# A change to a kernel

A Trainium2 kernel in Tile for eight cores. Each change is traced through the code before it is run; then its result is given, and at the end why.

## The inputs

The reference program's inputs, by name, type and shape, before any split over the cores:

~~~text
L0_attn_x: bfloat16 [8, 1024, 256]
L0_attn_W_kv_down: bfloat16 [256, 128]
L0_attn_W_k_up: bfloat16 [128, 256]
L0_attn_W_v_up: bfloat16 [128, 256]
L0_attn_W_q: bfloat16 [256, 256]
L0_attn_W_q_rope: bfloat16 [256, 32]
L0_attn_W_k_rope: bfloat16 [128, 32]
L0_attn_W_o: bfloat16 [256, 256]
L0_ffn_wqkv: bfloat16 [2, 256, 1536]
L0_ffn_q_scale: bfloat16 [2, 64]
L0_ffn_k_scale: bfloat16 [2, 64]
L0_ffn_wo: bfloat16 [2, 512, 256]
L0_ffn_ln_g: bfloat16 [2, 256]
L0_ffn_ln_b: bfloat16 [2, 256]
L0_ffn_w1: bfloat16 [2, 256, 1364]
L0_ffn_b1: bfloat16 [2, 1364]
L0_ffn_w2: bfloat16 [2, 682, 256]
L0_ffn_b2: bfloat16 [2, 256]
~~~

## The kernel

This version passes the check below. Parts that the changes do not touch are left out, as marked.

~~~python
import math
from contextlib import ExitStack
import numpy as np
import ml_dtypes
from concourse import mybir
import concourse.bass as bass
from concourse.libnrt import logical_to_physical_core_id, get_dma_mask_from_physical, PhysicalAddress
BF = mybir.dt.bfloat16
F32 = mybir.dt.float32
I32 = mybir.dt.int32
A = mybir.ActivationFunctionType
O = mybir.AluOpType
AX = mybir.AxisListType
PSUM = bass.MemoryType.PSUM
NBLK, W, D = 8, 1024, 256
NC_ = 4
C = 256
HT = 114
HID = 682
LNS = 40
S1S = 1.0 / math.sqrt(48.0)
NEGBIG = -3.0e38
SAFE_BOUND = 60.0
LNSET = "natural_log_exp_and_others"
NOSYNC = mybir.DependencyInfo(mybir.DependencyClass.NoSync, mybir.DependencyReason.DATA)
def input_shard_spec():
    return {"L0_attn_x": (("core_a", "core_b", "hbm"), None, None)}
def _bf(a):
    return np.ascontiguousarray(a.astype(ml_dtypes.bfloat16))
CM_ID, CM_SH, CM_CA, CM_EB, CM_QE, CM_RE, CM_S4, CM_N = 0, 128, 256, 384, 512, 544, 576, 704
def _consts():
# ... lines 32 to 39 left out
    base = (half + 0.4 * 64) / (1.4 * 64)
    sc = base[:, None] ** ((t[None, :] - W // 2) / 64.0)
    c, s = np.cos(fr), np.sin(fr)
    xp = np.stack([c * sc, s * sc, c / sc, s / sc], 1)
    xp = np.concatenate([xp] * 4, 0)
    cm = np.zeros((128, CM_N), np.float64)
# ... lines 46 to 55 left out
    cm[0, CM_S4:CM_S4 + 128] = 1.0
    return _bf(rope), _bf(xp), _bf(cm)
class Clock:
    def __init__(self):
        self.clk = dict.fromkeys(("pe", "act", "dve", "pool"), 0.0)
        self.t, self.used, self.held, self.free = 0.0, set(), [], {}
        self.keys, self.when = [], {}
    def begin(self, t):
        self.t, self.used, self.held, self.keys, self.start = t, set(), [], [], t
    def op(self, e, cost):
        self.clk[e] = max(self.clk[e], self.t) + cost
        self.used.add(e)
    def slot(self, tag, n):
        i = self.free.setdefault((tag, "n"), 0)
        self.free[tag, "n"] = i + 1
        k = (tag, i % n)
        self.t = max(self.t, self.free.get(k, 0.0))
        self.held.append(k)
    def end(self, y):
        last = max([self.clk[e] for e in self.used] + [self.t])
        for k in self.held:
            self.free[k] = last
        if y == 0 or y == "proj":
            r = max(self.clk["pe"] if "pe" in self.used else 0.0, self.t)
        elif isinstance(y, float):
            r = max(last, self.start + y)
        else:
            r = last + 0.3
        for k in self.keys:
            self.when[k] = max(r, last)
        return r
    def add(self, k):
        self.keys.append(k)
        self.when[k] = self.t
    def __contains__(self, k):
        return k in self.when
    def clear(self):
        self.when.clear()
class Eng:
    RATE = {"pe": (1300.0, 0.0), "act": (1200.0, 0.1), "dve": (1300.0, 0.06), "pool": (550.0, 0.06)}
    def __init__(self, eng, key, ck):
        self.eng, self.key, self.ck = eng, key, ck
    def __getattr__(self, name):
        f = getattr(self.eng, name)
        if name in ("dma_start", "preload_act_table_set"):
            return f
        def call(*a, **k):
            o = k["out"] if "out" in k else a[0]
            n = 1
            for d in o.shape[1:]:
                n *= d
            rate, fix = Eng.RATE[self.key]
            self.ck.op(self.key, n / rate + fix)
            return f(*a, **k)
        return call
class Act:
    def __init__(self, tc, sc):
        self.tc, self.sc = tc, sc
        self.reset()
    def reset(self):
        self.head, self.seg, self.pending = None, [], False
    def rec(self, r):
        ins = r.ins
        if self.pending and self.seg:
            for i in self.seg:
                self.tc.add_manual_dep(ins, i.name, NOSYNC, reason="act order")
            self.head, self.seg, self.pending = ins, [ins], False
        else:
            self.pending = False
            if self.head is not None:
                self.tc.add_manual_dep(ins, self.head.name, NOSYNC, reason="act order")
            self.seg.append(ins)
        return r
    def fence(self):
        self.pending = True
    def act(self, *a, **k):
        return self.rec(self.sc.activation(*a, **k))
    def copy(self, *a, **k):
        return self.sc.copy(*a, **k)
def kernel(tc, ins, outs):
    nc = tc.nc
    DONE = ck = Clock()
    v, g, sc, pe = (Eng(e, k, ck) for e, k in ((nc.vector, "dve"), (nc.gpsimd, "pool"), (nc.scalar, "act"), (nc.tensor, "pe")))
    sy = nc.sync
    act = Act(tc, sc)
    out = outs[0]
    pid = nc.partition_id()
# ... lines 143 to 147 left out
    pool = lambda name, bufs, **k: es.enter_context(tc.tile_pool(name=name, bufs=bufs, **k))
    cst = pool("cst", 1)
    psS = pool("psS", 2, space=PSUM)
    psM = pool("psM", 4, space=PSUM)
    def mm(shape=(128, 512), dt=F32, nm="mm"):
        ck.slot("mm", 4)
        return psM.tile(list(shape), dt, name=nm, tag="mm")
    wk = pool("wk", 1, reuse_waits="tile")
    w2p = pool("w2p", 2, reuse_waits="tile")
    w3p = pool("w3p", 4, reuse_waits="tile")
    pp1 = pool("pp1", 8, reuse_waits="tile")
    pp2 = pool("pp2", 6, reuse_waits="tile")
    X = cst.tile([128, NBLK, D], BF, name="X")
    xr = ins["L0_attn_x"][0].rearrange("(b p) d -> p b d", p=128)
    cm = cst.tile([128, CM_N], BF, name="cm")
    wkd = cst.tile([128, 2, 128], BF, name="wkd")
    wqr = cst.tile([128, 2, 64], BF, name="wqr")
    wkr = cst.tile([128, 64], BF, name="wkr")
    wq = cst.tile([128, 2, 256], BF, name="wq")
    wku = cst.tile([128, 256], BF, name="wku")
    rope = [pp2.tile([128, 2, 512], BF, name=f"rope{h}", tag="pt2") for h in range(2)]
    wvu = cst.tile([128, 256], BF, name="wvu")
    qsr = cst.tile([1, 4, 64], BF, name="qsr")
    xp = cst.tile([128, 4, W], BF, name="xp")
    wo0 = cst.tile([128, 2, 256], BF, name="wo_s1")
    b1r = [w2p.tile([128, 6, C], BF, name=f"b1r{l}", tag="u") for l in range(2)]
    b1r = [t[0:1].rearrange("p a b -> p (a b)") for t in b1r]
    b2r = cst.tile([1, 2, 256], BF, name="b2r")
    lgb = cst.tile([4, 256], BF, name="lgb")
    wst, LW = [], [{}, {}]
    wkv_r = [ins["L0_ffn_wqkv"][l].rearrange("(k p) c -> p k c", p=128) for l in range(2)]
    sy.dma_start(out=X[:, 0:2], in_=xr[:, 0:2])
    sc.dma_start(out=cm[:], in_=cm_d[:, :])
    sy.dma_start(out=wkd[:], in_=ins["L0_attn_W_kv_down"].rearrange("(k p) c -> p k c", p=128))
    sy.dma_start(out=wku[:], in_=ins["L0_attn_W_k_up"][:, :])
# ... lines 183 to 190 left out
    for l in range(1):
        wst.append(w2p.tile([128, 2, 2, 2, C], BF, name=f"wst{l}", tag="raw"))
# ... lines 193 to 195 left out
    for l in range(1, 2):
        wst.append(w2p.tile([128, 2, 2, 2, C], BF, name=f"wst{l}", tag="raw"))
    WST = wst
    wst = [t[:].rearrange("p k a b c -> p k (a b c)") for t in wst]
    for l in range(2):
        d = LW[l]
        d["wv"] = cst.tile([128, 2, 512], BF, name=f"wv{l}")
        d["wo"] = cst.tile([128, 4, 256], BF, name=f"wo{l}")
        d["w1"] = cst.tile([128, 2, 1364], BF, name=f"w1{l}")
        d["w2"] = cst.tile([HT, 6, 256], BF, name=f"w2{l}")
    def load_a(l):
        sy.dma_start(out=LW[l]["wv"][:], in_=wkv_r[l][:, :, 1024:1536])
        sy.dma_start(out=LW[l]["wo"][:], in_=ins["L0_ffn_wo"][l].rearrange("(k p) c -> p k c", p=128))
    def load_f(l):
        sy.dma_start(out=LW[l]["w1"][:], in_=ins["L0_ffn_w1"][l].rearrange("(k p) c -> p k c", p=128))
        sy.dma_start(out=LW[l]["w2"][:, 0:5], in_=ins["L0_ffn_w2"][l, 0:5 * HT].rearrange("(k p) c -> p k c", p=HT))
        sy.dma_start(out=LW[l]["w2"][0:HID - 5 * HT, 5], in_=ins["L0_ffn_w2"][l, 5 * HT:HID])
    def load_1():
        sy.dma_start(out=wo0[:], in_=ins["L0_attn_W_o"].rearrange("(k p) c -> p k c", p=128))
        sy.dma_start(out=xp[:], in_=xp_d[:, :, :])
        load_a(0)
    def load_2():
        for l in range(2):
            sy.dma_start(out=b1r[l][:, 0:1364], in_=ins["L0_ffn_b1"][l].unsqueeze(0))
        sy.dma_start(out=b2r[:].rearrange("p l c -> p (l c)"), in_=ins["L0_ffn_b2"].rearrange("l c -> (l c)").unsqueeze(0))
        sy.dma_start(out=lgb[0:2], in_=ins["L0_ffn_ln_g"][:, :])
        sy.dma_start(out=lgb[2:4], in_=ins["L0_ffn_ln_b"][:, :])
        sy.dma_start(out=WST[1][:].rearrange("p k a b c -> p k (a b c)"), in_=wkv_r[1][:, :, 0:1024])
        load_f(0)
    def ld(f, *a):
        f(*a)
        yield
    ident = cm[:, CM_ID:CM_ID + 128]
    warm = psS.tile([128, 2, 512], F32, name="warm", tag="S")
    for i in range(4):
        pe.matmul(warm[:, i % 2], lhsT=ident, rhs=cm[:, 0:512], start=True, stop=True)
    act.rec(sc.preload_act_table_set(LNSET))
    epst = cst.tile([128, 3], F32, name="epst")
    g.memset(epst[:, 0:1], 1e-5)
    g.memset(epst[:, 1:2], 0.5 * LNS * math.log(2.0))
    g.memset(epst[:, 2:3], 1e-35)
    wqp = cst.tile([128, 2, 4, 128], BF, name="wqp")
    wkp = cst.tile([128, 4, 2, 128], BF, name="wkp")
    g.memset(wkp[:], 0.0)
    g.memset(wqp[:], 0.0)
    ones = cst.tile([1, 256], BF, name="ones")
    QB = [cst.tile([128, 4, 2, C], BF, name=f"qb{i}") for i in range(2)]
    va = cst.tile([128, NBLK, 16, 17], BF, name="va")
# ... lines 244 to 248 left out
    def ln_rstd(p, mv, nb, nm):
        r = p.tile([128, nb], F32, name=f"rs{nm}", tag=f"rs{nm}")
        act.act(r[:], mv, A.Ln, bias=epst[:, 0:1])
        act.act(r[:], r[:], A.Exp, scale=-0.5)
        return r
    xT = cst.tile([128, 2, W], BF, name="xT")
    ckv = cst.tile([128, W], BF, name="ckv")
    rp = cst.tile([64, W], BF, name="rp")
    mx = cst.tile([32, 4], F32, name="mx")
    PRO = set()
    def wprep():
        for e in range(2):
            for m in range(2):
                v.tensor_copy(wkp[:, :, m, 64 * e + 16 * m:64 * e + 16 * m + 16],
                              wku[:].rearrange("p (t e m d) -> p e m t d", e=2, m=2, d=16)[:, e, m])
            for k in range(2):
                v.tensor_copy(wqp[:, k, :, 64 * e:64 * e + 32], wq[:, k].rearrange("p (t e d) -> p e t d", e=2, d=32)[:, e])
        v.tensor_scalar_mul(wqr[:, :, 32:48], wqr[:, :, 16:32], -1.0)
        v.tensor_copy(wqr[:, :, 48:64], wqr[:, :, 0:16])
        v.tensor_scalar_mul(wkr[:, 32:48], wkr[:, 16:32], -1.0)
        v.tensor_copy(wkr[:, 48:64], wkr[:, 0:16])
    def pro(b0, nb):
        n = 128 * nb
        cs = slice(128 * b0, 128 * b0 + n)
        rt = rope[b0 // 4]
        rs = slice(128 * (b0 % 4), 128 * (b0 % 4) + n)
        st = w2p.tile([128, 4, 6], F32, name="st", tag="st")
        mv = w2p.tile([128, 4, 2], F32, name="mv", tag="mv")
        for b in range(nb):
            v.bn_stats(st[:, b], X[:, b0 + b])
            v.bn_aggr(mv[:, b], st[:, b])
        r = ln_rstd(w2p, mv[:, 0:nb, 1], nb, f"a{nb}")
        xn = pp2.tile([128, 4, D], BF, name="xn", tag="pt2")
        yield
        p = mm((128, 2, 512), BF, "tp")
        for b in range(nb):
            v.tensor_scalar(xn[:, b], X[:, b0 + b], mv[:, b, 0:1], r[:, b:b + 1], O.subtract, O.mult)
            for k in range(2):
                pe.transpose(p[:, k, b * 128:(b + 1) * 128], xn[:, b, k * 128:(k + 1) * 128], ident)
        v.tensor_copy(xT[:, :, cs], p[:, :, 0:n])
        if b0 == 0:
            wprep()
        yield
        p = mm()
        for k in range(2):
            pe.matmul(p[:, 0:n], lhsT=wkd[:, k], rhs=xT[:, k, cs], start=k == 0, stop=k == 1)
        act.copy(ckv[:, cs], p[:, 0:n])
        yield
        t12 = pp2.tile([128, 2, 512], BF, name="t12", tag="pt2")
        for hf in range(2):
            rr = mm((64, 512), F32, "rr")
            for k in range(2):
                pe.matmul(rr[0:32, 0:n], lhsT=wqr[:, k, 32 * hf:32 * hf + 32], rhs=xT[:, k, cs], start=k == 0, stop=k == 1)
            pe.matmul(rr[32:64, 0:n], lhsT=wkr[:, 32 * hf:32 * hf + 32], rhs=ckv[:, cs], start=True, stop=True)
            v.tensor_mul(t12[0:64, hf, 0:n], rr[:, 0:n], rt[0:64, hf, rs])
        v.tensor_add(rp[:, cs], t12[0:64, 0, 0:n], t12[0:64, 1, 0:n])
        yield
        for b in range(b0, b0 + nb, 2):
            p = mm((128, 2, 256))
            for i in range(2):
                pe.matmul(p[:, i], lhsT=ckv[:, (b + i) * 128:(b + i + 1) * 128], rhs=wvu[:], start=True, stop=True)
            v.tensor_copy(va[:, b:b + 2, :, 0:16], p[:].rearrange("p b (h d) -> p b h d", d=16))
            yield 0
    def norms(hf4):
        cs = slice(512 * hf4, 512 * hf4 + 512)
        sqr = pp2.tile([128, 2, 512], BF, name="sqr", tag="pt2")
        g.tensor_mul(sqr[0:64, 0], rp[:, cs], rp[:, cs])
        def ssq(i, sqt):
            p = mm((32, 512), F32, "ssq")
            for t in range(2):
                pe.matmul(p[0:16], lhsT=cm[:, CM_QE + 16 * t:CM_QE + 16 * t + 16], rhs=sqt[:, t], start=t == 0, stop=False)
            pe.matmul(p[0:16], lhsT=cm[0:64, CM_RE + 16 * i:CM_RE + 16 * i + 16], rhs=sqr[0:64, 0], start=False, stop=True)
            v.tensor_reduce(mx[0:16, 2 * i + hf4:2 * i + hf4 + 1], p[0:16], AX.X, O.max)
        prev = None
        for i in (1, 0):
            sqt = pp2.tile([128, 2, 512], BF, name="sqt", tag="pt2")
# ... lines 325 to 340 left out
    flag = cst.tile([1, 1], I32, name="flag")
    def guard():
        mxb = cst.tile([16, 2], BF, name="mxb")
        v.tensor_tensor(mxb[:, 0:1], mx[0:16, 0:1], mx[0:16, 1:2], O.max)
        v.tensor_tensor(mxb[:, 1:2], mx[0:16, 2:3], mx[0:16, 3:4], O.max)
        p = mm((1, 2, 16), F32, "fl")
        for i in range(2):
            pe.matmul(p[:, i], lhsT=mxb[:, i:i + 1], rhs=ident[0:16, 0:16], start=True, stop=True)
        fr = cst.tile([1, 64], F32, name="fr")
        v.tensor_copy(fr[:, 0:32], p[:].rearrange("p a b -> p (a b)"))
        v.tensor_mul(fr[:, 32:48], fr[:, 0:16], fr[:, 16:32])
        v.tensor_reduce(fr[:, 48:49], fr[:, 32:48], AX.X, O.max)
        v.tensor_scalar_mul(fr[:, 48:49], fr[:, 48:49], (S1S / SAFE_BOUND) ** 2)
        qs2 = w2p.tile([128, C], F32, name="qs2", tag="qs2")[0:1].rearrange("p (a b) -> p a b", a=4)
        g.tensor_mul(qs2, qsr[:], qsr[:])
        v.tensor_reduce(fr[:, 49:53], qs2, AX.X, O.max)
        v.tensor_mul(fr[:, 53:55], fr[:, 49:51], fr[:, 51:53])
        v.tensor_scalar_mul(fr[:, 53:55], fr[:, 53:55], (8.0 / SAFE_BOUND) ** 2)
        v.tensor_reduce(fr[:, 55:56], fr[:, 53:55], AX.X, O.max)
        v.tensor_tensor(fr[:, 56:57], fr[:, 55:56], fr[:, 48:49], O.max)
        v.tensor_scalar(flag[:], fr[:, 56:57], 1.0, None, O.is_le)
        yield
    QS = []
    gb = cst.tile([128, 2, 4], F32, name="gb")
    b2b = cst.tile([128, 2, 256], BF, name="b2b")
    for l in range(2):
        LW[l]["wp"] = cst.tile([128, 2, 2, 2, 2, 128], BF, name=f"wp{l}")
        LW[l]["b1"] = cst.tile([128, 12], F32, name=f"b1{l}")
        QS.append(cst.tile([128, 8], F32, name=f"qs{l}"))
    def lc_w(l):
        d = LW[l]
        for k in range(2):
            for qk in range(2):
                for gr in range(2):
                    c0 = qk * 512 + gr * 256
                    v.tensor_copy(d["wp"][:, k, qk, gr].rearrange("p a (h x) -> p a h x", x=32),
                                  wst[l][:, k, c0:c0 + 256].rearrange("p (h a x) -> p a h x", a=2, x=32))
            yield
    def lc_q(l):
        qsx = wk.tile([128, 2, 2, C], BF, name="qsx", tag="aa")[0:1].rearrange("p a b c -> p (a b c)")[:, 0:512]
        qsx = qsx.rearrange("p (q f r d) -> p q f r d", q=2, f=2, r=4)
        for qk in range(2):
            g.tensor_copy(qsx[:, qk], qsr[:, 2 * qk + l].rearrange("p (h d) -> p h d", h=2).unsqueeze(2).to_broadcast((1, 2, 4, 32)))
        p = mm((128, 4), F32, "prep")
        for qk in range(2):
            for hf in range(2):
                pe.matmul(p[:, 2 * qk + hf:2 * qk + hf + 1], lhsT=qsx[:, qk, hf].rearrange("p r d -> p (r d)"),
                          rhs=ones[:, 0:1], start=True, stop=True)
        v.tensor_copy(QS[l][:, 0:4], p[:])
        v.tensor_scalar_mul(QS[l][:, 4:8], p[:], -1.0)
        yield
    def lc_b(l):
        p = mm((128, 12), F32, "prep")
        b1 = LW[l]["b1"]
        for m in range(12):
            c0 = (m // 6) * HID + (m % 6) * HT
            sz = HT if m % 6 < 5 else HID - 5 * HT
            pe.matmul(p[0:sz, m:m + 1], lhsT=b1r[l][:, c0:c0 + sz], rhs=ones[:, 0:1], start=True, stop=True)
        for m0 in (0, 6):
            z = HID - 5 * HT
            v.tensor_copy(b1[0:HT, m0:m0 + 5], p[0:HT, m0:m0 + 5])
            v.tensor_copy(b1[0:z, m0 + 5:m0 + 6], p[0:z, m0 + 5:m0 + 6])
        yield
        if l == 0:
            p = mm((128, 2, 4), BF, "prep")
            for k in range(2):
                pe.transpose(p[:, k], lgb[:, k * 128:(k + 1) * 128], ident[0:4, 0:4])
            v.tensor_copy(gb[:], p[:])
            p = mm((128, 2, 256), F32, "prep")
            pe.matmul(p[:].rearrange("p a b -> p (a b)"), lhsT=ones[:, 0:128], rhs=b2r[:].rearrange("p l c -> p (l c)"), start=True, stop=True)
            act.copy(b2b[:], p[:])
            yield
    RING = {}
    for nm, sh in (("xs", [128, 2 * C + 1]), ("vt", [128, 2, 8, 65]), ("kT", [128, 2, 2, C]), ("last", [128, 128]),
                   ("hT2", [128, 2, C]), ("res", [128, 2, 256])):
        for l in range(2):
            for i in range(2):
                t = RING[nm, l, i] = cst.tile(sh, BF, name=f"{nm}{l}{i}")
                if nm == "vt":
                    g.memset(t[:, :, :, 64:65], 1.0)
    def ring(nm, l, c):
        return RING[nm, l, c % 2]
    ka = cst.tile([128, 4, 2, W], BF, name="ka")
    Y = cst.tile([128, NBLK, D], BF, name="Y")
    X1 = X
    land = nc.dram_tensor("land", [2, 8, 128, 4 * D], BF)
    CH = [{}, {}]
    safe = [False]
    QA = {}
    def wait(*keys):
        while any(k not in DONE for k in keys):
            yield "spin"
        if keys:
            yield ("at", max(DONE.when[k] for k in keys))
    def s1q(c):
        yield from wait(*([("s1", c - 2)] if c > 1 else []))
        cs = slice(C * c, C * c + C)
        qa = QB[c % 2]
        QA[c] = qa
        for t0 in (0, 2):
            p = mm((128, 2, C), F32, "pq")
            for i in range(2):
                for k in range(2):
                    pe.matmul(p[:, i], lhsT=wqp[:, k, t0 + i], rhs=xT[:, k, cs], start=k == 0, stop=k == 1)
            act.copy(qa[0:64, t0:t0 + 2, 0], p[0:64])
            v.tensor_copy(qa[64:128, t0:t0 + 2, 1], p[64:128])
            yield 0
        for t0 in range(4):
            p = mm((128, 2, C), F32, "pk")
            for i in range(2):
                pe.matmul(p[:, i], lhsT=wkp[:, t0, i], rhs=ckv[:, cs], start=True, stop=True)
            if t0 % 2:
                act.copy(ka[:, t0, :, cs], p[:])
            else:
                v.tensor_copy(ka[:, t0, :, cs], p[:])
            yield 0
        for e in range(2):
            sy.dma_start(out=qa[64 * e + 32:64 * e + 64, :, e], in_=rp[0:32, cs].unsqueeze(1).to_broadcast((32, 4, C)))
            sy.dma_start(out=ka[64 * e + 32:64 * e + 64].rearrange("p t m n -> p (t m) n")[:, :, cs],
                         in_=rp[32:64, cs].unsqueeze(1).to_broadcast((32, 8, C)))
        DONE.add(("q", c))
        yield
    def neg_rows(M):
        nm = w2p.tile([128, 2, 4], BF, name="nm", tag="nm")
        v.tensor_scalar_mul(nm[:], M[:], -1.0)
        NM = wk.tile([128, 4, C], BF, name="NM", tag="lnt")
        v.memset(NM[:], 0.0)
        for h in range(4):
            p = mm((1, 2, 128), BF, "nt")
            for qb in range(2):
                pe.transpose(p[:, qb], nm[:, qb, h:h + 1], ident)
            v.tensor_copy(NM[0:1, h], p[:].rearrange("p a b -> p (a b)"))
        return NM
    def s1_max(c, T):
        M = w2p.tile([128, 2, 4], F32, name="M1", tag="M1")
        for qb in range(2):
            n = (2 * c + qb + 1) * 128
            for e in range(2):
                for m in range(2):
                    s = psS.tile([128, 1024], F32, name="sm", tag="S")
                    for o0 in range(0, n, 512):
                        w_ = min(512, n - o0)
                        pe.matmul(s[:, o0:o0 + w_], lhsT=QA[c][64 * e:64 * e + 64, T, e, qb * 128:qb * 128 + 128],
                                  rhs=ka[64 * e:64 * e + 64, T, m, o0:o0 + w_], start=True, stop=True)
                    t_ = pp1.tile([128, 1024], BF, name="smt", tag="pt")
                    act.copy(t_[:, 0:n], s[:, 0:n])
                    g.affine_select(out=t_[:, n - 128:n], in_=t_[:, n - 128:n], pattern=[[-1, 128]], compare_op=O.is_ge,
                                    fill=NEGBIG, base=0, channel_multiplier=1)
                    v.tensor_reduce(M[:, qb, 2 * e + m:2 * e + m + 1], t_[:, 0:n], AX.X, O.max)
        return neg_rows(M)
    def loc_max(gr, qT, kT, prev):
        M = w2p.tile([128, 2, 4], F32, name="M1", tag="M1")
        for qb in range(2):
# ... lines 494 to 499 left out
            for h in range(4):
                r0 = 32 * h
                s = psS.tile([128, 1024], F32, name="sm", tag="S")
                for i, (kt, kb, _) in enumerate(js):
                    for hf in range(2):
                        pe.matmul(s[:, 128 * i:128 * i + 128], lhsT=qT[r0:r0 + 32, gr, hf, qb * 128:qb * 128 + 128],
                                  rhs=kt[r0:r0 + 32, gr, hf, kb * 128:kb * 128 + 128], start=hf == 0, stop=hf == 1,
                                  tile_position=(r0, 0))
                t_ = pp1.tile([128, 1024], BF, name="smt", tag="pt")
                act.copy(t_[:, 0:n], s[:, 0:n])
                for i, (_, _, cur) in enumerate(js):
                    sg = -1 if cur else 1
                    ap = t_[:, 128 * i:128 * i + 128]
                    g.affine_select(out=ap, in_=ap, pattern=[[sg, 128]], compare_op=O.is_ge, fill=NEGBIG, base=0,
                                    channel_multiplier=-sg)
                v.tensor_reduce(M[:, qb, h:h + 1], t_[:, 0:n], AX.X, O.max)
        return neg_rows(M)
    s4 = cm[:, CM_S4:CM_S4 + 128]
    def s1(c):
        yield from wait(("q", c))
        qa = QA[c]
        ob = wk.tile([128, 2, 256], BF, name="ob", tag="ob")
        def scores(T, m, NM):
            P = []
            for t in range(c, -1, -1):
                ck.slot("S", 2)
                s = psS.tile([128, 2, 512], F32, name="s1", tag="S")
                pt = pp1.tile([128, 2, 512], BF, name="pt", tag="pt")
                for i in range(2):
                    kb = 2 * t + i
                    q0 = 128 if (t == c and i == 1) else 0
                    o_ = s[:, i].rearrange("p (e n) -> p e n", e=2)[:, :, q0:C]
                    pe.matmul(o_, lhsT=ka[:, T, m, kb * 128:(kb + 1) * 128], rhs=qa[:, T, :, q0:C], start=True, stop=NM is None)
                    if NM is not None:
                        for e in range(2):
                            pe.matmul(s[:, i, C * e + q0:C * e + C], lhsT=s4, rhs=NM[:, 2 * e + m, q0:C], start=False, stop=True)
                if t < c:
                    act.act(pt[:], s[:], A.Exp, scale=S1S)
                else:
                    act.act(pt[:, 0], s[:, 0], A.Exp, scale=S1S)
                    pv1 = pt[:, 1].rearrange("p (e n) -> p e n", e=2)[:, :, 128:C]
                    act.act(pv1, s[:, 1].rearrange("p (e n) -> p e n", e=2)[:, :, 128:C], A.Exp, scale=S1S)
                    for i in range(2):
                        ap = pt[:, i].rearrange("p (e n) -> p e n", e=2)[:, :, 128 * i:128 * i + 128]
                        g.affine_select(out=ap, in_=ap, pattern=[[0, 2], [1, 128]],
                                        compare_op=O.is_ge, fill=0.0, base=0, channel_multiplier=-1)
                P.insert(0, pt)
                yield 0
            return P
        def pv(T, m, P):
            o = mm((128, 2, 2, 17), F32, "o1")
            for qb in range(2):
                nk = 2 * c + qb + 1
                order = list(range(nk)) if c else list(range(nk - 1, -1, -1))
                for e in range(2):
                    for n_, kb in enumerate(order):
                        col = C * e + 128 * qb
                        pe.matmul(o[:, qb, e], lhsT=P[kb // 2][:, kb % 2, col:col + 128],
                                  rhs=va[:, kb, 4 * T + 2 * e + m], start=n_ == 0, stop=n_ == nk - 1)
            rc = w2p.tile([128, 2, 2], F32, name="rc", tag="rc")
            v.reciprocal(rc[:], o[:, :, :, 16])
            v.tensor_mul(ob[:, :, 64 * T:64 * T + 64].rearrange("p b (e m d) -> p b e m d", e=2, d=16)[:, :, :, m], o[:, :, :, 0:16],
                         rc[:].unsqueeze(3).to_broadcast((128, 2, 2, 16)))
        todo = None
        for T in range(4):
            NM = s1_max(c, T) if safe[0] else None
            for m in range(2):
                P = yield from scores(T, m, NM)
                if todo:
                    pv(*todo)
                todo = (T, m, P)
                yield 0
        yield 1.5
        pv(*todo)
        yield
        p = mm((128, 2, C), BF, "tp")
        for b in range(2):
            for k in range(2):
                pe.transpose(p[:, k, b * 128:(b + 1) * 128], ob[:, b, k * 128:(k + 1) * 128], ident)
        oT = wk.tile([128, 2, C], BF, name="oT1", tag="oT1")
# ... lines 580 to 586 left out
        st = w2p.tile([128, 2, 6], F32, name="st1", tag="st1")
        mv = w2p.tile([128, 2, 2], F32, name="mv1", tag="mv1")
        for b in range(2):
            v.bn_stats(st[:, b], X1[:, b0 + b])
            v.bn_aggr(mv[:, b], st[:, b])
        r = ln_rstd(w2p, mv[:, :, 1], 2, "b")
        for b in range(2):
            v.tensor_scalar(Y[:, b0 + b], X1[:, b0 + b], mv[:, b, 0:1], r[:, b:b + 1], O.subtract, O.mult)
        DONE.add((0, c))
        DONE.add(("s1", c))
        yield 5.0
    def attn(l, c):
        yield from wait(*([] if safe[0] else [("lcq", l)]))
        yield from wait((l, c), *([(l, c - 1, "kv")] if c else []))
        d = LW[l]
        cs = slice(C * c, C * c + C)
# ... lines 603 to 608 left out
        CH[l]["xs"] = xs
        p = mm((128, 2, C), BF, "tp")
        for b in range(2):
            for k in range(2):
                pe.transpose(p[:, k, b * 128:(b + 1) * 128], Y[:, b0 + b, k * 128:(k + 1) * 128], ident)
        act.copy(xs[:, 0:C], p[:, 0])
        act.copy(xs[:, C + 1:2 * C + 1], p[:, 1])
        hT = [xs[:, 0:C], xs[:, C:2 * C]]
        yield
        raw = w2p.tile([128, 2, 2, 2, C], BF, name="raw", tag="raw")
        TB = []
        for qk in range(2):
            T = w3p.tile([128, 2, 2, C], BF, name="tb", tag="tb")
            q_ = QS[l]
            v.tensor_scalar_mul(T[:, :, 0], xp[:, 2 * qk:2 * qk + 2, cs], q_[:, 2 * qk:2 * qk + 1])
            v.tensor_scalar_mul(T[:, 0, 1], xp[:, 2 * qk, cs], q_[:, 2 * qk + 1:2 * qk + 2])
            v.tensor_scalar_mul(T[:, 1, 1], xp[:, 2 * qk + 1, cs], q_[:, 2 * qk + 5:2 * qk + 6])
            TB.append(T)
        rb = w2p.tile([128, 2, 2, C], BF, name="rb", tag="rb")
        sqs = []
        for qk in range(2):
            for gr in range(2):
                p = mm((128, 2, C), F32, "pr")
                for hf in range(2):
                    for k in range(2):
                        pe.matmul(p[:, hf], lhsT=d["wp"][:, k, qk, gr, hf], rhs=hT[k], start=k == 0, stop=k == 1)
                if gr == 0:
                    act.copy(raw[:, qk, gr], p[:])
                else:
                    v.tensor_copy(raw[:, qk, gr], p[:])
                sq = w3p.tile([128, 2, C], BF, name="sq", tag="sq")
                g.tensor_mul(sq[:], raw[:, qk, gr], raw[:, qk, gr])
                sqs.append(sq)
                yield "proj" if qk == 1 and gr == 0 else (0 if qk * 2 + gr < 3 else None)
        for qk in range(2):
            ss = mm((128, 2, C), F32, "ss")
            for gr in (1, 0):
                for hf in range(2):
                    pe.matmul(ss[:, gr], lhsT=cm[:, CM_EB:CM_EB + 128], rhs=sqs[2 * qk + gr][:, hf], start=hf == 0, stop=hf == 1)
            lnt = wk.tile([128, 2, C], F32, name="lnt", tag="lnt")
            act.act(lnt[:], ss[:], A.Ln, scale=float(2.0 ** LNS), bias=epst[:, 2:3])
            act.act(rb[:, qk], lnt[:], A.Exp, scale=-0.5, bias=epst[:, 1:2])
            v.tensor_scalar_min(rb[:, qk], rb[:, qk], 1e12)
            yield 0
        vt = ring("vt", l, c)
        for b in range(2):
            p = mm()
            for k in range(2):
                pe.matmul(p[:], lhsT=hT[k][:, b * 128:(b + 1) * 128], rhs=d["wv"][:, k], start=k == 0, stop=k == 1)
            act.copy(vt[:, b, :, 0:64], p[:].rearrange("p (h d) -> p h d", d=64))
        yield
        qT = w2p.tile([128, 2, 2, C], BF, name="qT", tag="qT")
        kT = ring("kT", l, c)
        for qk, dst in ((0, qT), (1, kT)):
            rw = raw[:, qk]
            v.tensor_mul(rw, rw, rb[:, qk].unsqueeze(2).to_broadcast((128, 2, 2, C)))
            aa = wk.tile([128, 2, 2, C], BF, name="aa", tag="aa")
            T = TB[qk]
            v.tensor_mul(aa[:], rw, T[:, 0].unsqueeze(1).to_broadcast((128, 2, 2, C)))
            v.tensor_mul(rw, rw, T[:, 1].unsqueeze(1).to_broadcast((128, 2, 2, C)))
            for hf in range(2):
                v.tensor_add(dst[:, :, hf], aa[:, :, hf], rw[:, :, 1 - hf])
            yield
        assert c == 0 or (l, c - 1, "kv") in DONE
        prev = CH[l].get("prev")
        CH[l]["prev"] = (kT, vt)
        DONE.add((l, c, "kv"))
        on = wk.tile([128, 2, 512], BF, name="on", tag=f"on{l}")
        PT = []
        for gr in range(2):
            pts = []
            PT.append(pts)
            ck.slot("S", 2)
            ck.slot("S", 2)
            S = [psS.tile([128, 2, 512], F32, name="s2", tag="S") for _ in range(2)]
            jobs = [(kT, 0, 128, 0, 256), (kT, 128, 384, 128, 128)]
            if prev:
                jobs.insert(0, (prev[0], 128, 0, 0, 128))
            NM = loc_max(gr, qT, kT, prev) if safe[0] else None
            for kt, k0, o0, q0, n in jobs:
                for hf in range(2):
                    for pe_ in range(4):
                        r0 = 32 * pe_
                        lm = pe.matmul(S[pe_ // 2][:, pe_ % 2, o0:o0 + n], lhsT=kt[r0:r0 + 32, gr, hf, k0:k0 + 128],
                                  rhs=qT[r0:r0 + 32, gr, hf, q0:q0 + n], start=hf == 0, stop=hf == 1 and NM is None,
                                  tile_position=(r0, 0))
                if NM is not None:
                    for h in range(4):
                        lm = pe.matmul(S[h // 2][:, h % 2, o0:o0 + n], lhsT=s4, rhs=NM[:, h, q0:q0 + n], start=False, stop=True)
            for pr in range(2):
                s = S[pr]
                pt = pp2.tile([128, 2, 512], BF, name="pt2", tag="pt2")
                z = 0 if prev else 128
                act.act(pt[:, :, z:512], s[:, :, z:512], A.Exp, scale=8.0)
                pv = pt[:].rearrange("p e (i s n) -> p e i s n", s=2, n=128)
                ap = pv[:, :, :, 1]
                g.affine_select(out=ap, in_=ap, pattern=[[0, 2], [0, 2], [1, 128]], compare_op=O.is_ge, fill=0.0,
                                base=0, channel_multiplier=-1)
                if prev:
                    ap = pv[:, :, :, 0]
                    g.affine_select(out=ap, in_=ap, pattern=[[0, 2], [0, 2], [-1, 128]], compare_op=O.is_ge, fill=0.0,
                                    base=0, channel_multiplier=1)
                else:
                    ap = pv[:, :, 1, 0]
                    g.affine_select(out=ap, in_=ap, pattern=[[0, 2], [-1, 128]], compare_op=O.is_ge, fill=0.0,
                                    base=0, channel_multiplier=1)
                pts.append(pt)
            yield 0 if gr == 0 else None
        for gr in range(2):
            pts = PT[gr]
            for qb in range(2):
                o = mm((128, 4, 65), F32, "o2")
                for h in range(4):
                    pt = pts[h // 2][:, h % 2]
                    js = [(256 * qb + 128, vt[:, qb])]
                    if qb == 1:
                        js.insert(0, (256, vt[:, 0]))
                    elif prev:
                        js.insert(0, (0, prev[1][:, 1]))
                    for n_, (o0, vv) in enumerate(js):
                        om = pe.matmul(o[:, h], lhsT=pt[:, o0:o0 + 128], rhs=vv[:, 4 * gr + h], start=n_ == 0, stop=n_ == len(js) - 1)
                        if gr == 0 and qb == 0 and h == 0 and n_ == 0:
                            tc.add_manual_dep(om.ins, lm.ins.name, NOSYNC, reason="pe order")
                rc = w2p.tile([128, 4], F32, name="rc2", tag="rc2")
                v.reciprocal(rc[:], o[:, :, 64])
                v.tensor_mul(on[:, qb, 256 * gr:256 * gr + 256].rearrange("p (h d) -> p h d", d=64), o[:, :, 0:64],
                             rc[:].unsqueeze(2).to_broadcast((128, 4, 64)))
            yield 0 if gr == 0 else None
        oT = wk.tile([128, 4, C], BF, name="oT2", tag="oT2")
        p = mm((128, 4, C), BF, "tp")
        for b in range(2):
            for k in range(4):
                pe.transpose(p[:, k, b * 128:(b + 1) * 128], on[:, b, k * 128:(k + 1) * 128], ident)
        v.tensor_copy(oT[:], p[:])
        p = mm((128, 2, 256))
        for b in range(2):
            for k in range(4):
                pe.matmul(p[:, b], lhsT=oT[:, k, b * 128:(b + 1) * 128], rhs=d["wo"][:, k], start=k == 0, stop=k == 3)
        v.tensor_add(Y[:, b0:b0 + 2], p[:], Y[:, b0:b0 + 2])
        yield 2.5
        yield from wait(*([] if safe[0] else [("lcb", l)]))
        sh = mm((128, 2, 128), F32, "sh")
        for b in range(2):
            if b == 1:
                pb = Y[:, b0, 128:256]
            else:
                pb = CH[l].get("last")
            pe.matmul(sh[:, b], lhsT=cm[:, CM_SH:CM_SH + 128], rhs=Y[:, b0 + b, 128:256], start=True, stop=pb is None)
            if pb is not None:
                pe.matmul(sh[:, b], lhsT=cm[:, CM_CA:CM_CA + 128], rhs=pb, start=False, stop=True)
        if c < NC_ - 1:
            last = ring("last", l, c)
            g.tensor_copy(last[:], Y[:, b0 + 1, 128:256])
            CH[l]["last"] = last[:]
        st = w2p.tile([128, 2, 2, 6], F32, name="stf", tag="stf")
        mv = w2p.tile([128, 2, 2], F32, name="mvf", tag="mvf")
        for b in range(2):
            v.bn_stats(st[:, b, 0], Y[:, b0 + b, 0:128])
            v.bn_stats(st[:, b, 1], sh[:, b])
            v.bn_aggr(mv[:, b], st[:, b].rearrange("p a s -> p (a s)"))
        r = ln_rstd(w2p, mv[:, :, 1], 2, "f")
        xn = w2p.tile([128, 2, D], BF, name="xn2", tag="xn2")
        for b in range(2):
            v.tensor_scalar(xn[:, b, 0:128], Y[:, b0 + b, 0:128], mv[:, b, 0:1], r[:, b:b + 1], O.subtract, O.mult)
            v.tensor_scalar(xn[:, b, 128:256], sh[:, b], mv[:, b, 0:1], r[:, b:b + 1], O.subtract, O.mult)
        hT2 = ring("hT2", l, c)
        p = mm((128, 2, C), BF, "tp")
        for b in range(2):
            for k in range(2):
                pe.transpose(p[:, k, b * 128:(b + 1) * 128], xn[:, b, k * 128:(k + 1) * 128], ident)
        for k in range(2):
            v.tensor_scalar(hT2[:, k], p[:, k], gb[:, k, l:l + 1], gb[:, k, 2 + l:3 + l], O.mult, O.add)
        CH[l]["hT", c] = hT2
        res = ring("res", l, c)
        g.tensor_add(res[:], Y[:, b0:b0 + 2], b2b[:, l].unsqueeze(1).to_broadcast((128, 2, 256)))
        if l == 1:
            g.tensor_add(res[:], res[:], X1[:, b0:b0 + 2])
        CH[l]["res", c] = res[:]
        yield 4.5
    def ffn1(l, c):
        d = LW[l]
        hT2 = CH[l]["hT", c]
        u = w2p.tile([128, 6, C], BF, name="u", tag=f"u")
        for m in range(6):
            sz = HT if m < 5 else HID - 5 * HT
            p = mm((128, 2, C), F32, "pf")
            for ag in (1, 0):
                c0 = ag * HID + m * HT
                for k in range(2):
                    pe.matmul(p[0:sz, ag], lhsT=d["w1"][:, k, c0:c0 + sz], rhs=hT2[:, k], start=k == 0, stop=k == 1)
            gl = w2p.tile([128, C], BF, name="gl", tag="gl")
            act.act(gl[0:sz], p[0:sz, 1], A.Gelu, bias=d["b1"][0:sz, 6 + m:7 + m])
            v.scalar_tensor_tensor(u[0:sz, m], p[0:sz, 0], d["b1"][0:sz, m:m + 1], gl[0:sz], O.add, O.mult)
            yield 0 if m < 5 else None
        CH[l]["u", c] = u
    def ffn2(l, c):
        d = LW[l]
        b0 = 2 * c
        u = CH[l]["u", c]
        p = mm((128, 2, 256))
        for b in range(2):
            for m in range(6):
                sz = HT if m < 5 else HID - 5 * HT
                pe.matmul(p[:, b], lhsT=u[0:sz, m, b * 128:(b + 1) * 128], rhs=d["w2"][0:sz, m], start=m == 0, stop=m == 5)
        v.tensor_add((Y if l == 0 else X1)[:, b0:b0 + 2], p[:], CH[l]["res", c])
        DONE.add((l + 1, c))
        yield
    def run(*gens):
        q = [[max(ck.clk["pe"], 0.0), i, x] for i, x in enumerate(gens) if x is not None]
        while q:
            q.sort(key=lambda e: e[:2])
            e = q[0]
            ck.begin(e[0])
            y = next(e[2], "end")
            if y == "end":
                ck.end(None)
                q.pop(0)
            elif y == "spin":
                assert len(q) > 1
                e[0] = q[1][0] + 0.01
            elif isinstance(y, tuple):
                e[0] = max(e[0], y[1])
            else:
                e[0] = ck.end(y)
    def chain(*gens):
        for x in gens:
            yield from x
    def gelus(*gens):
        act.fence()
        run(*gens)
        act.fence()
        act.rec(sc.preload_act_table_set(LNSET))
    def until(gen, mark):
        while True:
            x = next(gen, "end")
            if x in (mark, "end"):
                return
            yield x
    def send(cc, ci):
        for arm in tc.SwitchCoreId([mybir.EngineType.Pool]):
            r = arm.logical % 8
            me = logical_to_physical_core_id(arm.logical, arm.node_id_4)
            if r == 0:
                if ci == 0:
                    cc.wait_entry_barrier(synchronizes=[land[:, :, :, :]])
            else:
                dst = logical_to_physical_core_id(arm.logical - r, arm.node_id_4)
                pa = PhysicalAddress.from_phys(dst, node_id=arm.node_id_4)
                cc.remote_dma(land[ci, r], X1[:, 4 * ci:4 * ci + 4].rearrange("p b d -> p (b d)"), remote_sem=cc.sems[ci],
                              pid=pa.pnc, routing_id=pa.rid, dma_engine_mask=get_dma_mask_from_physical(me, dst))
    def recv(cc):
        for arm in tc.SwitchCoreId([mybir.EngineType.Pool]):
            r = arm.logical % 8
            me = logical_to_physical_core_id(arm.logical, arm.node_id_4)
            if r == 0:
                for ci in range(2):
                    tot = sum(bin(get_dma_mask_from_physical(logical_to_physical_core_id(arm.logical + q, arm.node_id_4), me)).count("1")
                              for q in range(1, 8))
                    cc.wait_inc(cc.sems[ci], tot, acquire=[land[ci]])
    with es:
        cc = es.enter_context(tc.collective(replica_groups=[list(range(8))], shared_outs=[land[:, :, :, :]], sems=2))
        def group(*gens):
            act.fence()
            run(*gens)
            act.fence()
            act.rec(sc.preload_act_table_set(LNSET))
        run(pro(0, 2))
        run(s1q(0))
        load_1()
        def mark(k):
            DONE.add(k)
            yield
        run(chain(s1(0), s1(1), s1(2)),
            chain(pro(2, 2), s1q(1), lc_w(0), lc_q(0), mark(("lcq", 0)), ld(load_2), pro(4, 4), mark("pro"), s1q(2), lc_b(0), mark(("lcb", 0)), ld(load_a, 1), ld(load_f, 1),
                  lc_w(1), lc_q(1), lc_b(1), mark(("lcq", 1)), mark(("lcb", 1)), s1q(3)),
            chain(attn(0, 0), attn(0, 1)),
            chain(wait("pro"), norms(0), norms(1), guard()))
        ok = nc.values_load(flag[0:1, 0:1], min_val=0, max_val=1)
        with tc.If(ok > 0) as cond:
            act.reset()
            p02, p10 = attn(0, 2), attn(1, 0)
            group(chain(ffn1(0, 0), ffn2(0, 0), ffn1(0, 1), ffn2(0, 1)), until(p02, "proj"))
            run(s1(3), chain(p10, attn(1, 1)), chain(p02, attn(0, 3)))
            p12 = attn(1, 2)
            group(chain(ffn1(0, 2), ffn2(0, 2), ffn1(0, 3), ffn2(0, 3), ffn1(1, 0), ffn2(1, 0), ffn1(1, 1), ffn2(1, 1)), until(p12, "proj"))
            send(cc, 0)
            run(p12, attn(1, 3))
            group(chain(ffn1(1, 2), ffn2(1, 2), ffn1(1, 3), ffn2(1, 3)))
            send(cc, 1)
        with cond.Else():
            act.reset()
            act.rec(sc.preload_act_table_set(LNSET))
            safe[0] = True
            CH[0].clear()
            CH[1].clear()
            DONE.clear()
            sy.dma_start(out=X[:], in_=xr)
            for c in range(NC_):
                run(s1q(c))
                run(s1(c))
            for l in range(2):
                for c in range(NC_):
                    run(attn(l, c))
                    gelus(ffn1(l, c))
                    run(ffn2(l, c))
            send(cc, 0)
            send(cc, 1)
# ... lines 916 to 923 left out
~~~

## The check

Each version is built for the chip and then run in the instruction-level simulator with its race detector on. The run must end, and the outputs must be finite and agree with the reference within bounds. A version can fail by a data race, a semaphore race, a deadlock, NaN or inf, wrong values, a read of memory that it has not written, or a refusal by the build. The simulator fills memory that was never written with NaN and refuses most reads of bytes that still belong to an earlier tile. Tile gives a tile its slot at its first write; tiles of one tag take their slots in the order in which the code first writes them, while other ready work may be reordered; a deadlock over slots is found when the kernel is built.

## Change 1, to the kernel above

~~~diff
--- before.py
+++ after.py
@@ -155,8 +155,8 @@
     wk = pool("wk", 1, reuse_waits="tile")
     w2p = pool("w2p", 2, reuse_waits="tile")
     w3p = pool("w3p", 4, reuse_waits="tile")
-    pp1 = pool("pp1", 8, reuse_waits="tile")
-    pp2 = pool("pp2", 6, reuse_waits="tile")
+    pp1 = pool("pp1", 7, reuse_waits="tile")
+    pp2 = pool("pp2", 5, reuse_waits="tile")
     X = cst.tile([128, NBLK, D], BF, name="X")
     xr = ins["L0_attn_x"][0].rearrange("(b p) d -> p b d", p=128)
     cm = cst.tile([128, CM_N], BF, name="cm")
@@ -414,12 +414,12 @@
     for nm, sh in (("xs", [128, 2 * C + 1]), ("vt", [128, 2, 8, 65]), ("kT", [128, 2, 2, C]), ("last", [128, 128]),
                    ("hT2", [128, 2, C]), ("res", [128, 2, 256])):
         for l in range(2):
-            for i in range(2):
+            for i in range(3 if nm in ("hT2", "res") else 2):
                 t = RING[nm, l, i] = cst.tile(sh, BF, name=f"{nm}{l}{i}")
                 if nm == "vt":
                     g.memset(t[:, :, :, 64:65], 1.0)
     def ring(nm, l, c):
-        return RING[nm, l, c % 2]
+        return RING[nm, l, c % (3 if nm in ("hT2", "res") else 2)]
     ka = cst.tile([128, 4, 2, W], BF, name="ka")
     Y = cst.tile([128, NBLK, D], BF, name="Y")
     X1 = X
@@ -519,7 +519,7 @@
         yield from wait(("q", c))
         qa = QA[c]
         ob = wk.tile([128, 2, 256], BF, name="ob", tag="ob")
-        def scores(T, m, NM):
+        def scores(T, m, NM, old):
             P = []
             for t in range(c, -1, -1):
                 ck.slot("S", 2)
@@ -544,6 +544,9 @@
                         g.affine_select(out=ap, in_=ap, pattern=[[0, 2], [1, 128]],
                                         compare_op=O.is_ge, fill=0.0, base=0, channel_multiplier=-1)
                 P.insert(0, pt)
+                if old and t == max(c - 1, 0):
+                    yield 0
+                    pv(*old)
                 yield 0
             return P
         def pv(T, m, P):
@@ -564,9 +567,7 @@
         for T in range(4):
             NM = s1_max(c, T) if safe[0] else None
             for m in range(2):
-                P = yield from scores(T, m, NM)
-                if todo:
-                    pv(*todo)
+                P = yield from scores(T, m, NM, todo)
                 todo = (T, m, P)
                 yield 0
         yield 1.5
@@ -650,6 +651,7 @@
             act.act(rb[:, qk], lnt[:], A.Exp, scale=-0.5, bias=epst[:, 1:2])
             v.tensor_scalar_min(rb[:, qk], rb[:, qk], 1e12)
             yield 0
+        yield from wait(*([("pv", l, c - 1)] if c else []))
         vt = ring("vt", l, c)
         for b in range(2):
             p = mm()
@@ -657,6 +659,7 @@
                 pe.matmul(p[:], lhsT=hT[k][:, b * 128:(b + 1) * 128], rhs=d["wv"][:, k], start=k == 0, stop=k == 1)
             act.copy(vt[:, b, :, 0:64], p[:].rearrange("p (h d) -> p h d", d=64))
         yield
+        yield from wait(*([("sc", l, c - 1)] if c else []))
         qT = w2p.tile([128, 2, 2, C], BF, name="qT", tag="qT")
         kT = ring("kT", l, c)
         for qk, dst in ((0, qT), (1, kT)):
@@ -673,7 +676,7 @@
         prev = CH[l].get("prev")
         CH[l]["prev"] = (kT, vt)
         DONE.add((l, c, "kv"))
-        on = wk.tile([128, 2, 512], BF, name="on", tag=f"on{l}")
+        on = w2p.tile([128, 2, 512], BF, name="on", tag="on")
         PT = []
         for gr in range(2):
             pts = []
@@ -713,6 +716,8 @@
                     g.affine_select(out=ap, in_=ap, pattern=[[0, 2], [-1, 128]], compare_op=O.is_ge, fill=0.0,
                                     base=0, channel_multiplier=1)
                 pts.append(pt)
+            if gr == 1:
+                DONE.add(("sc", l, c))
             yield 0 if gr == 0 else None
         for gr in range(2):
             pts = PT[gr]
@@ -733,6 +738,8 @@
                 v.reciprocal(rc[:], o[:, :, 64])
                 v.tensor_mul(on[:, qb, 256 * gr:256 * gr + 256].rearrange("p (h d) -> p h d", d=64), o[:, :, 0:64],
                              rc[:].unsqueeze(2).to_broadcast((128, 4, 64)))
+            if gr == 1:
+                DONE.add(("pv", l, c))
             yield 0 if gr == 0 else None
         oT = wk.tile([128, 4, C], BF, name="oT2", tag="oT2")
         p = mm((128, 4, C), BF, "tp")
@@ -747,6 +754,7 @@
         v.tensor_add(Y[:, b0:b0 + 2], p[:], Y[:, b0:b0 + 2])
         yield 2.5
         yield from wait(*([] if safe[0] else [("lcb", l)]))
+        yield from wait(*([(l, c - 1, "last")] if c else []))
         sh = mm((128, 2, 128), F32, "sh")
         for b in range(2):
             if b == 1:
@@ -760,6 +768,7 @@
             last = ring("last", l, c)
             g.tensor_copy(last[:], Y[:, b0 + 1, 128:256])
             CH[l]["last"] = last[:]
+            DONE.add((l, c, "last"))
         st = w2p.tile([128, 2, 2, 6], F32, name="stf", tag="stf")
         mv = w2p.tile([128, 2, 2], F32, name="mvf", tag="mvf")
         for b in range(2):
@@ -814,9 +823,10 @@
         DONE.add((l + 1, c))
         yield
     def run(*gens):
-        q = [[max(ck.clk["pe"], 0.0), i, x] for i, x in enumerate(gens) if x is not None]
+        gens = [x if isinstance(x, tuple) else (x, 0.0) for x in gens]
+        q = [[ck.clk["pe"], i, x, b] for i, (x, b) in enumerate(gens)]
         while q:
-            q.sort(key=lambda e: e[:2])
+            q.sort(key=lambda e: (e[0] - e[3], e[1]))
             e = q[0]
             ck.begin(e[0])
             y = next(e[2], "end")
@@ -825,7 +835,7 @@
                 q.pop(0)
             elif y == "spin":
                 assert len(q) > 1
-                e[0] = q[1][0] + 0.01
+                e[0] = q[1][0] - q[1][3] + e[3] + 0.01
             elif isinstance(y, tuple):
                 e[0] = max(e[0], y[1])
             else:
@@ -878,7 +888,7 @@
         def mark(k):
             DONE.add(k)
             yield
-        run(chain(s1(0), s1(1), s1(2)),
+        run((chain(s1(0), s1(1), s1(2), s1(3)), 2.0),
             chain(pro(2, 2), s1q(1), lc_w(0), lc_q(0), mark(("lcq", 0)), ld(load_2), pro(4, 4), mark("pro"), s1q(2), lc_b(0), mark(("lcb", 0)), ld(load_a, 1), ld(load_f, 1),
                   lc_w(1), lc_q(1), lc_b(1), mark(("lcq", 1)), mark(("lcb", 1)), s1q(3)),
             chain(attn(0, 0), attn(0, 1)),
@@ -886,13 +896,12 @@
         ok = nc.values_load(flag[0:1, 0:1], min_val=0, max_val=1)
         with tc.If(ok > 0) as cond:
             act.reset()
-            p02, p10 = attn(0, 2), attn(1, 0)
-            group(chain(ffn1(0, 0), ffn2(0, 0), ffn1(0, 1), ffn2(0, 1)), until(p02, "proj"))
-            run(s1(3), chain(p10, attn(1, 1)), chain(p02, attn(0, 3)))
-            p12 = attn(1, 2)
-            group(chain(ffn1(0, 2), ffn2(0, 2), ffn1(0, 3), ffn2(0, 3), ffn1(1, 0), ffn2(1, 0), ffn1(1, 1), ffn2(1, 1)), until(p12, "proj"))
+            group(chain(ffn1(0, 0), ffn2(0, 0), ffn1(0, 1), ffn2(0, 1)))
+            run(attn(0, 2), attn(0, 3), attn(1, 0))
+            group(chain(ffn1(0, 2), ffn2(0, 2), ffn1(0, 3), ffn2(0, 3), ffn1(1, 0), ffn2(1, 0)))
+            run(attn(1, 1), attn(1, 2), attn(1, 3))
+            group(chain(ffn1(1, 1), ffn2(1, 1)))
             send(cc, 0)
-            run(p12, attn(1, 3))
             group(chain(ffn1(1, 2), ffn2(1, 2), ffn1(1, 3), ffn2(1, 3)))
             send(cc, 1)
         with cond.Else():
~~~

### Trace

1. Hunks in order.
 - `pp1` goes 8→7 and `pp2` 6→5 (tags `pt`, `pt2`; 2048 bytes a slot).
 - Rings `hT2` and `res` go from 2 to 3 tiles per layer, and `ring` uses modulo 3 for them.
 - `scores` takes `old` and calls `pv(*old)` inside its loop; the later `pv(*todo)` goes.
 - `attn` gains trace-time waits on `("pv", l, c-1)`, `("sc", l, c-1)` and `(l, c-1, "last")`, with matching `DONE.add` lines.
 - `on` moves from `wk` tags `on0`/`on1` to `w2p` tag `on`.
 - `run` accepts `(gen, bias)` pairs, sorts by time minus bias, and adjusts spins.
 - `s1(3)` joins the first run with bias 2.0.
 - In the `If` arm the `until(..., "proj")` prefixes go. `run(attn(0, 2), attn(0, 3), attn(1, 0))` and `run(attn(1, 1), attn(1, 2), attn(1, 3))` replace the old runs.

2. Space. `hT2` is 2·256·2 = 1024 bytes and `res` is 1024. One extra tile of each in two layers is +4096. `pp1` loses 2048 and `pp2` loses 2048. `on` was two tiles of 2048 and still is. The net is zero.

3. Does the third ring tile cover the deferred FFN? In the second attention run (1,1), (1,2) and (1,3) all leave `hT`/`res` alive until the later groups. Their indices are 1, 2, 0, which are distinct. Layer 0 leaves c = 2 and 3, indices 2 and 0, after c = 0 and 1 were consumed. No tile is overwritten before its reader is traced.

4. `pp1` with 7 slots, at c = 3. The old P holds 4 tiles. `t == max(c - 1, 0)` is t = 2, the second new tile, so 6 are live when `pv(*old)` is traced. The third new tile is the seventh and the fourth reuses a released slot. At c = 0 the hook fires at t = 0. Every c fires it exactly once, so no pv is lost; the last is `pv(*todo)` after `yield 1.5`.

5. Trace waits. `wait` spins until a key is in `DONE`. `("sc", l, c)`, `("pv", l, c)` and `(l, c, "last")` are each added by the attn of the previous chunk. "last" is added only for `c < NC_ - 1`, and c = 3 is never awaited. In the Else arm every attn runs to its end before the next, so no spin occurs there. `s1(3)` waits on `("q", 3)`, added by `s1q(3)`, which needs `("s1", 1)`; no cycle.

6. `run` bookkeeping. Entries are `[t, i, x, b]`, and generators are not tuples, so each becomes `(x, 0.0)`. The spin formula places the spinner 0.01 behind the next entry in biased time. This is sound.

7. First run, `pp2` at 5. `rope` holds two slots at the start, attn takes four `pt2` tiles, and `norms` takes `sqr` and `sqt`. Part of `norms` is left out, so its pressure cannot be settled here; no finding rests on it.

8. New concurrency: `run(attn(0, 2), attn(0, 3), attn(1, 0))`. Call these A, C, B. C spins on `(0, 2, "kv")`. A needs `(0,2)` and `(0,1,"kv")`; B needs `(1,0)`, which `ffn2(0, 0)` added in the group before. So A and B both start at once, from the top, and interleave.
 Suspicion: `sq = w3p.tile(..., tag="sq")` has 4 slots, and each attn writes 4 tiles before its first `ss` reads any. Two attns interleaved want 8. In the code before, `until(p02, "proj")` had already traced A's first three before B began.

9. The interleaving, by the `Clock`, with T0 = `clk["pe"]` = 0 at the run's start.
 - A's first step has four transposes (0.39) and two act copies (0.31 each), then a plain `yield` (last + 0.3), so A is due at 0.92. B shares the engines and is due at about 1.54.
 - Each projection has four 256-column matmuls: 0.79 on pe. It yields 0 or "proj" for the first three, so the next time is the pe clock.
 - A0 at 0.92 leaves pe 1.71. B0 at 1.54 leaves 2.50. A1 at 1.71 leaves 3.29. B1 at 2.50 leaves 4.08. A2 at 3.29 leaves 4.87. B2 at 4.08 leaves 5.66 (its `mm` slot is free at about 4.8). A3 at 4.87. B3 at 5.66.
 So the `sq` tiles are written in code order A0 B0 A1 B1 A2 B2 A3 B3.

10. The `ss` order. After the fourth projection the yield is `None`, so the next time is last + 0.3, and last is the pool clock. Each `g.tensor_mul` of 512 costs 512/550 + 0.06 = 0.99. A3's multiply ends at about 7.99 and B3's at 8.98, so A resumes at about 8.29 and B at 9.28. ss(A, qk=0) costs 4·0.197 = 0.79 on pe and yields 0, so A is due again at 9.08, before 9.28. Hence the traced order is ss(A,0), ss(A,1), ss(B,0). The gap 0.99 against 0.79 does not depend on where the pool clock starts, while the pool is the last engine.

11. Are these orders jointly feasible with 4 `sq` slots?
 - A0, B0, A1, B1 fill the four slots.
 - ss(A,0) reads `sqs[0]` and `sqs[1]`, that is A0 and A1, so two slots come free. The eight `pr` tiles ahead of it in tag `mm` need only the copy into `raw` and one read-out, not `sq`, so ss(A,0) can proceed.
 - A2 and B2, next in tag order, take those two slots.
 - A3 now needs a slot. The holders are B0, B1, A2, B2. B0 and B1 are released by ss(B,0). A2 is released by ss(A,1). B2 is released by ss(B,1).
 - ss(A,1) starts with `for gr in (1, 0)`, so its first matmul reads `sqs[3]`, which is A3. It cannot be the releaser.
 - ss(B,0) is ready in data, but it is a tile of tag `mm` first written after ss(A,1) in code order, so it may not be written first. ss(B,1) comes later still.
 The cycle is A3 → slot of B0 → ss(B,0) → `mm` order behind ss(A,1) → A3.

12. Could something break it? Four `mm` buffers do not help, since the block is the order of first writes and not a lack of slots. Reordering across tags is allowed, but A3 may not overtake B2 in `sq`, and even if it could, B2 is already ready once its `raw` half is copied. `raw` has two slots, enough for A and B, so B2 really is able to take the slot.

13. Remaining places. The second run is serial at its heads: attn(1,2) waits on `(1, 1, "kv")` before touching `sq`, so no eightfold demand arises there. `on` with two slots shared by A, B and C is released once its transposes run. `send(cc, 0)` follows `ffn2(1, 1)`, so blocks 0–3 of `X1` are traced complete.

14. Weighing: data, ring indices and space hold. The one fault is the `sq`/`mm` cycle in steps 8–11, met while the kernel is built and so before any simulated value. Its weakest link is the hand-run clock: ss(A,1) leads ss(B,0) by about 0.2. The forecast is a deadlock over slots.

Verdict before the run: it deadlocks (chance of passing: 17 in 100).

### Result

The version deadlocked.

~~~text
concourse.bass_interp.DeadlockException: Deadlock detected!
Tile sq_2708 (needed by I-2709, InstTensorTensor from kernel.py::109) is waiting for a slot of tag 'sq' (without tag= or offset=, a tile's tag is its name) of pool 'w3p' (bufs=4); all of that tag's slots are held by sq_2668, sq_2684, sq_2692, sq_2700.
Tile tb_2955 (needed by I-2956, InstTensorScalarPtr from kernel.py::109) is waiting for a slot of tag 'tb' (without tag= or offset=, a tile's tag is its name) of pool 'w3p' (bufs=4); all of that tag's slots are held by tb_2639, tb_2653, tb_2657, tb_2951.
Tile s2_2831 (needed by I-2833, InstMatmult from kernel.py::109) is waiting for a slot of tag 'S' of pool 'psS' (bufs=2); all of that tag's slots are held by s2_2797, s2_2798.
If the tiles on a line above must be live at the same time, raise bufs= for their tag or give some of them another tag.
Core 0, ins I-2717, InstTensorTensor from kernel.py::109 deadlocked waiting for instruction I-2709, InstTensorTensor from kernel.py::109 to start in instruction I-2717
Core 0, ins I-2728, InstMatmult from kernel.py::109 deadlocked waiting for instruction I-2709, InstTensorTensor from kernel.py::109 to complete in instruction I-2728
Core 0, ins I-2734, InstActivation from kernel.py::109 deadlocked waiting for instruction 
~~~

## Trying a fix

Steps 9 to 11 found this cycle: `sq_2708` is A3, and `sq_2668`, `sq_2684`, `sq_2692`, `sq_2700` are B0, B1, A2, B2. Interleaved layers need separate slots; layer 1 can borrow `pp1` tag `pt`, idle in these runs, without enlarging a nearly full SBUF.

~~~diff
--- before.py
+++ after.py
@@ -638,5 +638,5 @@
                 else:
                     v.tensor_copy(raw[:, qk, gr], p[:])
-                sq = w3p.tile([128, 2, C], BF, name="sq", tag="sq")
+                sq = (pp1 if l else w3p).tile([128, 2, C], BF, name="sq", tag="pt" if l else "sq")
                 g.tensor_mul(sq[:], raw[:, qk, gr], raw[:, qk, gr])
                 sqs.append(sq)
~~~

Each layer now has at least four slots for its four squares, and attentions of one layer start only after the previous chunk's `kv`, so A3 needs no release by B. A 1024-byte tile fits a 2048-byte `pt` slot, so no space is added and the trace clock stays the same. The remaining risk is a hidden second cycle: two attentions can want eight `pt2` tiles of five, though the first `pv` can release two beforehand. Chance of passing: 79 in 100.

The patched version passed the check.

The run confirms that separate slots for the two layers remove the deadlock, and that no `pt2` cycle stands behind it in this order; the patched version was not run on a chip. The patch cures the fault for the check and keeps every overlap of change 1. It gives up the separation from `smt` in the `Else` arm, where layer 1's squares share `pt` slots. The try's "need separate slots" is too strict: the message also names a larger `bufs=` for the tag as a way out, at the price of space.

## Why change 1 failed

The deciding rule is the stated one that a tag's tiles are first written in the order of the code. It holds ss(B, qk=0) behind ss(A, qk=1) in tag `mm`, although its data are ready; the message, which is cut off above, does not show that edge in its printed part. The `tb` and `S` lines look like consequences.

On a chip. The build stops while the instructions are being ordered, so no program exists and nothing reaches a chip.

The trace in hindsight. The forecast was right, by the true cause. Steps 8 to 11 decided it.

Step 9's order is right, but step 10 has false times: "A3's multiply ends at about 7.99 and B3's at 8.98". Counted from step 9's zero, the Pool starts at 0.93 and runs back to back, so the seventh multiply of 0.991 ends at about 7.86 and the eighth at 8.85. A then resumes near 8.16 and is due again at 8.95, before B at 9.15; the lead stays 0.2.

Step 12's doubt is settled: B2 did take a slot. Step 7's `norms` pressure rests on left-out lines; the patched version passed with `pp2` at 5.

To carry over. When a change lets two generators that each write several tiles of one tag before any is read start together, write out the interleaved order of first writes against the slots. Then check whether the releasing read itself waits, through another tag's order, behind the blocked tile.
